# A change to a kernel

A Trainium2 kernel in raw Bass. Each change is traced through the code before it is run; then its result is given, and at the end why.

## The inputs

From the reference program:

~~~python
kernel_name = 'mk_decoder_postln_d1_seqx_r4_5c2a32'
~~~

The reference program's inputs, by name, type and shape:

~~~text
x: float32 [16, 112, 256]
ctx_2048: float32 [16, 375, 512]
mask_BxS2_if0: int32 [16, 375]
L0_attn_W_in: float32 [1024, 256]
L0_attn_conv_w: float32 [512, 4]
L0_attn_conv_b: float32 [512]
L0_attn_log_dt: float32 [512]
L0_attn_log_A_real: float32 [512, 8]
L0_attn_A_imag: float32 [512, 8]
L0_attn_C_re: float32 [512, 8]
L0_attn_C_im: float32 [512, 8]
L0_attn_D: float32 [512]
L0_attn_W_out: float32 [256, 512]
L0_xattn_W_in: float32 [256, 256]
L0_xattn_b_in: float32 [256]
L0_xattn_g_res: float32 [256]
L0_xattn_g_init: float32 [512]
L0_ffn_Wr: float32 [8, 256]
L0_ffn_br: float32 [8]
L0_ffn_W1: float32 [8, 1024, 256]
L0_ffn_b1: float32 [8, 1024]
L0_ffn_W2: float32 [8, 256, 1024]
L0_ffn_b2: float32 [8, 256]
~~~

## The kernel

This version passes the check below. Parts that the changes do not touch are left out, as marked.

~~~python
from contextlib import ExitStack
import math
import numpy as np
import concourse.bass as bass
from concourse import mybir
F32 = mybir.dt.float32
BF16 = mybir.dt.bfloat16
I32 = mybir.dt.int32
ALU = mybir.AluOpType
ACT = mybir.ActivationFunctionType
AX_X = mybir.AxisListType.X
NB, L, D = 16, 112, 256
H, MODES, TAPS = 512, 8, 4
C, PATCHES = 512, 375
NE, FF = 8, 1024
T = NB * L
P = 128
HT = H // P
DT = D // P
FT = FF // P
NC = 4
CB = NB // NC
CW = CB * L
NFFT = 2 * L
PT, PP = 3, 125
LO, LA = 16, L // 16
TILES = (T - NE) // P + NE
TPE = -(-T // P)
EPS = 1e-5
EPS_R = EPS * EPS / (1 + EPS)
LOGP = -0.001
DECAY = -math.log(-math.expm1(LOGP))
BCOEF = math.exp(LOGP)
MAGIC = 1.5 * 2.0 ** 23
# ... lines 35 to 40 left out
        full = np.zeros((P, a.shape[1]), np.float32)
# ... lines 42 to 44 left out
    put("iota", np.tile(np.arange(P), (P, 1)))
# ... lines 46 to 51 left out
    put("low_reset", np.tile((np.arange(LO) > 0).astype(float), (P, NB)))
# ... lines 53 to 84 left out
def need(engine, semaphore, value):
    if not (isinstance(value, int) and value <= 0):
        engine.wait_ge(semaphore, value)
def decoder_layer(nc, ins, out):
# ... lines 89 to 91 left out
    with ExitStack() as ctx:
        def sb(name, shape, dt=F32):
            return ctx.enter_context(nc.sbuf_tensor(name, shape, dt))
        def sem(name):
            return ctx.enter_context(nc.semaphore(name))
        x2_rows = nc.dram_tensor("x2_rows", (T + 1, D), F32, kind="Internal").ap()
        ps = ctx.enter_context(nc.psum_tensor("ps", [P, 8, 512], F32))
        class Region:
            def __init__(self, tensor, words):
                self.tensor, self.words, self.used = tensor, words, 0
            def cut(self, words, rows=P):
                self.used += words
                assert self.used <= self.words, (self.used, self.words)
                return self.tensor[0:rows, self.used - words:self.used]
        consts = sb("consts", [P, n_const])
        n_early = at["eps"][1]
        def const(name, rows=P):
            a, b = at[name]
            return consts[0:rows, a:b]
        ident = const("ident")
# ... lines 112 to 114 left out
        w_x = sb("w_x", [P, DT, D])
        g_res = sb("g_res", [P, DT])
        w_r = sb("w_r", [P, DT, NE])
        b_r = sb("b_r", [L, NE])
        g_init = sb("g_init", [L, D])
        b1 = sb("b1", [P, NE * FT])
        logits = sb("logits", [L, NB * NE])
        w1_flat = sb("w1", [P, NE * DT * FF])
        w1 = w1_flat[:, :].rearrange("p (e k f) -> p e k f", e=NE, k=DT)
# ... lines 124 to 128 left out
        n_prod = LA * LO * 2 * MODES
        k_prods = [w1_flat[:, 0:n_prod], w1_flat[:, n_prod:2 * n_prod], r.cut(n_prod)]
        assert 2 * n_prod <= 5 * nm
        k_tmp = r.cut(HT * LA * MODES).rearrange("p (h a m) -> p h a m", h=HT, a=LA)
        modes_a = r.cut(HT * LA * 2 * MODES).rearrange("p (h a m) -> p h a m", h=HT, a=LA)
        modes_c = r.cut(HT * LO * 2 * MODES).rearrange("p (h c m) -> p h c m", h=HT, c=LO)
        cplx = r.cut(HT * LA * MODES * 2).rearrange("p (s h a m) -> p s h a m", s=2, h=HT, a=LA)
        kern = r.cut(HT * L).rearrange("p (h l) -> p h l", h=HT)
        kern_t = r.cut(H, L)
        log_dt, dt, d_skip = r.cut(HT), r.cut(HT), r.cut(HT)
        ssm = r.cut(4 * HT * MODES).rearrange("p (s m) -> p s m", s=4)
# ... lines 140 to 164 stand in the diff
        w2 = w2_flat[:, :].rearrange("p (e m d) -> p e m d", e=NE, m=FT)
        r = Region(w2_flat, NE * FT * D)
        x_time = r.cut(NB * H, L).rearrange("p (b h) -> p b h", b=NB)
        hid_t = r.cut(DT * T).rearrange("p (k t) -> p k t", k=DT)
        w_in = r.cut(DT * 2 * H).rearrange("p (k h) -> p k h", k=DT)
        w_out = r.cut(HT * D).rearrange("p (k d) -> p k d", k=HT)
        spec = r.cut(3 * H, L).rearrange("p (s h) -> p s h", s=3)
        shared = sb("shared", [P, 2048])
# ... lines 173 to 199 stand in the diff
        rows_t = two(D)
        y_sum, y_row = two(D), two(D)
        rows = r.cut(4 * D).rearrange("p (r n) -> p r n", r=4)
        w1_now_at = [r.used]
        r.cut(DT * FF)
        w1_now_at.append(r.used)
# ... lines 206 to 223 left out
        loaded = {k: sem("loaded_" + k) for k in (
            "consts_early", "consts", "ssm", "w_in_x", "w_in_z", "conv", "w_out", "lens", "small", "b2", "w1", "w2", "pad")}
        hid_loaded = [sem(f"hid_loaded{c}") for c in range(NC)]
        digit_step, pick_set, at_ps, mark_set, at_set = (
            sem(s) for s in ("digit_step", "pick_set", "at_ps", "mark_set", "at_set"))
        ones_set, tri_set = sem("ones_set"), sem("tri_set")
        b_step, ends_ps, ends_sb, hits_set, count_ps = (
            sem(s) for s in ("b_step", "ends_ps", "ends_sb", "hits_set", "count_ps"))
        plug_set, fall_step, decay_set, decay_kept = (
            sem(s) for s in ("plug_set", "fall_step", "decay_set", "decay_kept"))
        k_exp, k_pool, k_phase, k_recip, k_sin, k_prod_set, k_sum = (
            sem(s) for s in ("k_exp", "k_pool", "k_phase", "k_recip", "k_sin", "k_prod_set", "k_sum"))
        kern_ps, kern_sb, spec_ps, spec_set = (sem(s) for s in ("kern_ps", "kern_sb", "spec_ps", "spec_set"))
        in_ps, acc_set, tap_set, conv_done, act_x, xt_ps, xt_set = (
            sem(s) for s in ("in_ps", "acc_set", "tap_set", "conv_done", "act_x", "xt_ps", "xt_set"))
        dft_ps, prod_set, y_set, z_ps, z_set, idft_ps, gate_set, out_ps = (
            sem(s) for s in ("dft_ps", "prod_set", "y_set", "z_ps", "z_set", "idft_ps", "gate_set", "out_ps"))
        x_loaded = [sem(f"x_loaded{q}") for q in range(2)]
        c_loaded = [sem(f"c_loaded{q}") for q in range(2)]
        pre_set, bn1_set, mv1_set, nr1_step, r1_set, x1r_set, x1_set = (
# ... lines 244 to 249 stand in the diff
            sem(s) for s in ("bn2_set", "mv2_set", "nr2_step", "r2_set", "x2_set"))
        x2_stored = [sem(f"x2_stored{q}") for q in range(2)]
        x2t_ps, x2t_set, logit_ps, logit_set = (
            sem(s) for s in ("x2t_ps", "x2t_set", "logit_ps", "logit_set"))
        r_step, one_hot_set, rank_ps, experts_set, pad_set = (
            sem(s) for s in ("r_step", "one_hot_set", "rank_ps", "experts_set", "pad_set"))
        place_set, in_tile_set, parts_set, token_ps, token_set = (
            sem(s) for s in ("place_set", "in_tile_set", "parts_set", "token_ps", "token_set"))
        rows_loaded = [sem(f"rows_loaded{q}") for q in range(4)]
        rows_out = [sem(f"rows_out{q}") for q in range(4)]
        rt_ps, rt_set, w1_now_set, ht_ps, ht_set, f_ps = (
            sem(s) for s in ("rt_ps", "rt_set", "w1_now_set", "ht_ps", "ht_set", "f_ps"))
# ... lines 262 to 270 left out
        def seq(pair, q, lag):
            par, half = (q - lag) % 2, pair + (q - lag) // 2
            b = 2 * half + par
            if isinstance(b, int) and not 0 <= b < NB:
                return None, par, half
            return b, par, half
# ... lines 277 to 299 left out
        def tile_of(group, q, lag, tiles):
            place, g = (q - lag) % F_UNROLL, group + (q - lag) // F_UNROLL
            i = F_UNROLL * g + place
            if isinstance(i, int) and not 0 <= i < tiles:
                return None, place, g
            return i, place, g
        def apart(engine, *waits):
            waits = [(s, v if isinstance(v, int) else engine.snap(v)) for s, v in waits]
            if not all(isinstance(v, int) for _, v in waits):
                engine.wait_ge(loaded["consts"], 16)
# ... lines 310 to 315 stand in the diff
            sp.dma_start(lens, ins["lens"]).then_inc(loaded["lens"], 16)
            sp.dma_start(consts[:, 0:n_early], ins["consts"][:, 0:n_early]).then_inc(loaded["consts_early"], 16)
            sp.dma_start(w_in[:, :, 0:H], ins["w_in"][:, :, 0:H]).then_inc(loaded["w_in_x"], 16)
            def load_hid(c):
                sp.dma_start(hid_t[:, :, c * CW:(c + 1) * CW], ins["x_t"][:, :, c * CW:(c + 1) * CW])\
                  .then_inc(hid_loaded[c], 16)
# ... lines 322 to 331 stand in the diff
                              (u[L:L + 1, 0, :], "b_x"), (u[L:L + 1, 1, :], "b_x"),
                              (decay[L:L + 1, :], "one_row")):
                sp.dma_start(dst, ins[name]).then_inc(loaded["small"], 16)
            sp.dma_start(b_r[:, :], ins["b_r"].to_broadcast([L, NE])).then_inc(loaded["small"], 16)
# ... lines 336 to 341 stand in the diff
                if b is not None:
                    sp.wait_ge(x2_set, b + 1)
                    sp.dma_start(x2_rows[bass.ds(b * L, L), :], x2[:, par, :]).then_inc(x2_stored[par], 16)
                b, par, half = seq(pair, q, 1)
                if b is not None:
# ... lines 347 to 352 stand in the diff
                need(sp, u_set, b - 1)
                need(sp, sq_set, b - 1)
                sp.dma_start(ctx_sb[:, par, :], ins["ctx"][b, :, :]).then_inc(c_loaded[par], 16)
                need(sp, pre_set, b - 1)
                sp.dma_start(x_res[:, par, :], ins["x"][b, :, :]).then_inc(x_loaded[par], 16)
                if isinstance(b, int) and b == 0:
                    sp.wait_ge(spec_set, HT)
                    sp.wait_ge(xt_ps, HT * NC)
# ... lines 361 to 367 stand in the diff
            sp.wait_ge(cross_ps, NB)
            sp.dma_start(shared[:, :], ins["b2"].to_broadcast([P, NE * D])).then_inc(loaded["b2"], 16)
            for e in range(NE // 2, NE):
                if e == NE - 1:
                    sp.wait_ge(rows_loaded[0], 16)
                sp.dma_start(w2[:, e, :, :], ins["w2"][:, e, :, :]).then_inc(loaded["w2"], 16)
        @block.gpsimd
        def _(pool):
# ... lines 376 to 378 left out
            g.memset(small_b, 1.0).then_inc(one_set, 1)
            pool.wait_ge(loaded["consts_early"], 16)
            g.tensor_copy(pick, ident[0:LA, 0:LA].unsqueeze(2).to_broadcast([LA, LA, L])).then_inc(pick_set, 1)
            g.tensor_scalar(below, const("iota", LA)[:, 0:LA].unsqueeze(2).to_broadcast([LA, LA, L]),
                            const("part", LA), None, ALU.is_gt).then_inc(pick_set, 1)
# ... lines 384 to 457 left out
            a_r, a_i = modes_a[:, :, :, 0:MODES], modes_a[:, :, :, MODES:2 * MODES]
            mul(a_r, cplx[:, 0], cr)
            mul(k_tmp, cplx[:, 1], ci)
            sub(a_r, a_r, k_tmp)
            mul(a_i, cplx[:, 0], ci)
            mul(k_tmp, cplx[:, 1], cr)
# ... lines 464 to 487 stand in the diff
                    need(pool, idft_ps, b)
                    g.tensor_tensor(y_spec[:, 0, :], prod[:, 0, :], prod[:, 1, :], ALU.subtract)
                    g.tensor_tensor(y_spec[:, 1, :], prod[:, 2, :], prod[:, 3, :], ALU.add).then_inc(y_set, 1)
                b, par, half = seq(pair, q, 2)
                if b is not None:
# ... lines 493 to 495 left out
                    g.tensor_tensor(ve[par][:, 0:2], var.to_broadcast([L, 2]), const("eps", L), ALU.add).then_inc(nr1_step, 1)
                    pool.wait_ge(nr1_step, 2 * b + 1)
                    g.tensor_tensor(n_[:, 0:2], ve[par][:, 0:2], m_half.to_broadcast([L, 2]), ALU.pow).then_inc(nr1_step, 1)
                    apart(pool, (nr1_step, 2 * b + 2))
                    g.tensor_scalar(n_[:, 2:4], n_[:, 0:2], mean, -1.0, ALU.mult, ALU.mult).then_inc(r1_set, 1)
                b, par, half = seq(pair, q, 3)
# ... lines 502 to 558 left out
        def _(act):
# ... lines 560 to 569 left out
            def a_step(c, h):
                unit = HT * c + h
                par = h % 2
                act.wait_ge(in_ps, unit + 1)
                need(act, act_x, unit - 1)
                a.activation(conv_acc[:, par, :], ps[:, h, 0:CW], ACT.Copy, scale=conv_w[:, h, TAPS - 1:TAPS])\
                 .then_inc(acc_set, 1)
            def a_silu(unit, h):
                par = h % 2
                act.wait_ge(conv_done, unit + 1)
                need(act, xt_ps, unit - 1)
                a.activation(conv_x[:, par, :], conv_acc[:, par, :], ACT.Silu, bias=conv_b[:, h:h + 1])\
                 .then_inc(act_x, 1)
            def a_move(c, h):
                unit = HT * c + h
                act.wait_ge(xt_ps, unit + 1)
# ... lines 586 to 588 left out
            def a_unit(c, h):
                before = (c, h - 1) if h else (c - 1, HT - 1)
                if not (isinstance(c, int) and before[0] < 0):
                    a_silu(HT * c + h - 1, (h - 1) % HT)
                if not (isinstance(c, int) and (c, h) == (NC - 1, HT - 1)):
                    a_step(*((c, h + 1) if h < HT - 1 else (c + 1, 0)))
# ... lines 595 to 628 stand in the diff
                    act.wait_ge(r1_set, b + 1)
                    need(act, x1t_ps, b - 1)
                    need(act, sum2_set, b - 1)
                    a.activation(x1_r[:, par, :], x1_pre[:, par, :], ACT.Identity, scale=nr[0][par][:, 1:2],
                                 bias=nr[0][par][:, 3:4]).then_inc(x1r_set, 1)
                    a.activation(x1[:, par, :], x1_pre[:, par, :], ACT.Identity, scale=nr[0][par][:, 0:1],
                                 bias=nr[0][par][:, 2:3]).then_inc(x1_set, 1)
                b, par, half = seq(pair, q, 4)
                if b is not None:
# ... lines 638 to 640 left out
                    a.activation(x2[:, par, :], x2_sum[:, par, :], ACT.Identity, scale=nr[1][par][:, 0:1],
                                 bias=nr[1][par][:, 1:2]).then_inc(x2_set, 1)
                b, par, half = seq(pair, q, 1)
                if b is not None:
                    if isinstance(b, int) and b == 0:
                        act.wait_ge(one_set, 1)
                    act.wait_ge(c_loaded[par], 16 * (half + 1))
                    need(act, cs_set, half)
# ... lines 649 to 682 stand in the diff
                if i is not None:
                    move_rows(i, place)
                i, place, gr = tile_of(group, q, 0, tiles)
                par = place % 2
                if i is not None:
                    e = act.value_load(tile_expert[0:1, bass.ds(i, 1)], min_val=0, max_val=NE - 1)
                    act.wait_ge(ht_ps, i + 1)
                    need(act, f_ps, i - 1)
                    for m in range(FT):
                        last = a.activation(h_t[:, par, m * P:(m + 1) * P],
                                            ps[:, 2 * par + m // 4, (m % 4) * P:(m % 4 + 1) * P], ACT.Relu,
                                            bias=b1[:, bass.ds(e * FT + m, 1)])
# ... lines 695 to 701 left out
            a.activation(token_parts[:, :, 1, :], in_tile, ACT.Copy, scale=const("part", L)).then_inc(parts_set, 1)
# ... lines 703 to 706 left out
        def _(dve):
# ... lines 708 to 730 left out
            phase(v.tensor_tensor(
                theta[:, 0:nm].rearrange("p (h l m) -> p h l m", h=HT, l=NLAG),
                const("lags").unsqueeze(1).unsqueeze(3).to_broadcast([P, HT, NLAG, MODES]),
                km[:, 2, :].rearrange("p (h m) -> p h m", h=HT).unsqueeze(2).to_broadcast([P, HT, NLAG, MODES]),
                ALU.mult))
            phase(v.tensor_scalar(theta[:, nm:2 * nm], theta[:, 0:nm], 0.25, None, ALU.add))
# ... lines 737 to 755 stand in the diff
                dve.wait_ge(acc_set, unit + 1)
                acc = conv_acc[:, par, :].rearrange("p (b t) -> p b t", b=CB)
                raw = ps[:, h, 0:CW].rearrange("p (b t) -> p b t", b=CB)
                for back in range(1, TAPS):
                    tap = TAPS - 1 - back
                    ins_ = v.scalar_tensor_tensor(acc[:, :, back:L], raw[:, :, 0:L - back],
                                                  conv_w[:, h, tap:tap + 1], acc[:, :, back:L],
                                                  ALU.mult, ALU.add)
                    if back < TAPS - 1:
                        ins_.then_inc(tap_set, 1)
                        dve.wait_ge(tap_set, (TAPS - 2) * unit + back)
                    else:
                        ins_.then_inc(conv_done, 1)
            dve.wait_ge(loaded["conv"], 48)
# ... lines 770 to 790 stand in the diff
            def step(pair, q):
                b, par, half = seq(pair, q, 0)
                if b is not None:
                    dve.wait_ge(dft_ps, b + 1)
                    dve.wait_ge(spec_set, HT)
                    need(dve, y_set, b)
# ... lines 797 to 814 stand in the diff
                    dve.wait_ge(out_ps, b + 1)
                    dve.wait_ge(x_loaded[par], 16 * (half + 1))
                    need(dve, x1_set, b - 1)
                    v.tensor_tensor(x1_pre[:, par, :], ps[0:L, 4, 0:D], x_res[:, par, :], ALU.add).then_inc(pre_set, 1)
# ... lines 819 to 822 left out
                b, par, half = seq(pair, q, 3)
                if b is not None:
                    dve.wait_ge(cross_ps, b + 1)
# ... lines 826 to 828 left out
                    v.tensor_tensor(s2, ps[0:L, 6, 0:D], x1[:, par, :], ALU.add).then_inc(sum2_set, 1)
                    dve.wait_ge(sum2_set, b + 1)
                    v.bn_stats(bn[1], s2).then_inc(bn2_set, 1)
                    apart(dve, (bn2_set, b + 1), (r2_set, b - 1))
                    v.bn_aggr(mv[1][par], bn[1]).then_inc(mv2_set, 1)
                b, par, half = seq(pair, q, 4)
                if b is not None:
# ... lines 836 to 848 stand in the diff
                     .then_inc(decay_set, 1)
            b_steps(dve, step)
            done = 0
# ... lines 852 to 857 left out
            dve.wait_ge(x2t_set, NB)
# ... lines 859 to 949 left out
        def _(pe):
# ... lines 951 to 953 left out
            for k in range(PT):
                last = m.transpose(ps[0:PP, 6, k * NB:(k + 1) * NB], ends[:, 2, k * PP:(k + 1) * PP],
                                   ident[0:NB, 0:NB])
            last.then_inc(ends_ps, 1)
            def a_in(c, h):
                unit = HT * c + h
                need(pe, conv_done, unit - HT + 1)
                for k in range(DT):
                    last_ = m.matmul(ps[:, h, 0:CW], w_in[:, k, h * P:(h + 1) * P],
                                     hid_t[:, k, bass.ds(c * CW, CW)], start=(k == 0), stop=(k == DT - 1))
                last_.then_inc(in_ps, 1)
            def a_turn(unit, h):
                pe.wait_ge(act_x, unit + 1)
                need(pe, xt_set, unit - 1)
                for b in range(CB):
                    last_ = m.transpose(ps[0:L, 4 + h % 2, b * P:(b + 1) * P],
                                        conv_x[:, h % 2, b * L:(b + 1) * L], ident)
                last_.then_inc(xt_ps, 1)
            def a_unit(c, h):
                a_in(c, h)
                a_turn(HT * c + h - 2, (h - 2) % HT)
            pe.wait_ge(loaded["w_in_x"], 16)
# ... lines 976 to 1002 stand in the diff
            a_turn(HT * NC - 1, HT - 1)
            pe.wait_ge(xt_set, HT * NC)
            def transform(pair, q):
                b, par, half = seq(pair, q, 0)
                if b is not None:
                    need(pe, prod_set, b)
# ... lines 1009 to 1052 stand in the diff
                    need(pe, gate_set, b)
                    for h in range(HT):
                        for s, name in enumerate(("g_re", "g_im")):
                            last_ = m.matmul(ps[:, 3, h * L:(h + 1) * L], y_spec[:, s, h * P:(h + 1) * P],
                                             const(name, L), start=(s == 0), stop=(s == 1))
                    last_.then_inc(idft_ps, 1)
                b, par, half = seq(pair, q, 3)
                if b is not None:
                    pe.wait_ge(x1r_set, b + 1)
                    need(pe, x1t_set, b)
                    for k in range(DT):
                        last_ = m.transpose(ps[:, 5, k * L:(k + 1) * L], x1_r[:, par, k * P:(k + 1) * P],
                                            ident[0:L, 0:L])
                    last_.then_inc(x1t_ps, 1)
# ... lines 1067 to 1072 stand in the diff
                                         start=(h == 0), stop=(h == HT - 1))
                    last_.then_inc(out_ps, 1)
                b, par, half = seq(pair, q, 4)
                if b is not None:
                    pe.wait_ge(x2_set, b + 1)
                    need(pe, x2t_set, b)
                    need(pe, logit_set, b)
                    for k in range(DT):
                        last_ = m.transpose(ps[:, 7, k * L:(k + 1) * L], x2[:, par, k * P:(k + 1) * P],
                                            ident[0:L, 0:L])
                    last_.then_inc(x2t_ps, 1)
# ... lines 1084 to 1090 stand in the diff
                                 start=(k == 0), stop=False)
                    pe.wait_ge(u_set, b + 1)
                    pe.wait_ge(decay_kept, b + 1)
                    m.matmul(ps[0:L, 6, 0:D], decay_b[:, par, :], u[:, par, :], start=False, stop=True)\
                     .then_inc(cross_ps, 1)
                b, par, half = seq(pair, q, 4)
                if b is not None:
                    pe.wait_ge(x2t_set, b + 1)
                    for k in range(DT):
                        last_ = m.matmul(ps[0:L, 7, 256:256 + NE], x2_t[:, par, k * L:(k + 1) * L], w_r[:, k, :],
# ... lines 1101 to 1109 left out
            for b in range(NB):
                pe.wait_ge(place_set, b + 1)
                for part in range(2):
                    last = m.matmul(ps[:, 2, 0:TILES], in_place[:, b, :], token_parts[:, b, part, :],
# ... lines 1114 to 1188 left out
    arrays, ins = {}, {}
# ... lines 1190 to 1192 left out
        ins[name] = nc.dram_tensor(f"in_{name}", x.shape, _mybir.dt.from_np(x.dtype), kind="ExternalInput").ap()
# ... lines 1194 to 1197 left out
~~~

## The check

Each version is built for the chip and then run in the instruction-level simulator with its race detector on. The run must end, and the outputs must be finite and agree with the reference within bounds. A version can fail by a data race, a semaphore race, a deadlock, NaN or inf, wrong values, a read of memory that it has not written, or a refusal by the build. The simulator fills memory that was never written with NaN and refuses most reads of bytes that still belong to an earlier tile. The race detector takes semaphore waits and drains, with what follows from them, as order. Queue order serves between TensorE's matmuls and transposes, except in the row-tile case below; on another engine it does not order a compute instruction's write after an earlier compute instruction's read, whatever the distance. It also counts as data races, when nothing orders them, two engines on one PSUM bank and 32-partition quadrant, reads included; two matmuls from different row tiles of one tiling mode into one bank and quadrant; and two Pool instructions in which different Q7 cores both read or both write the same 16 partitions, the cores being counted from each operand's start partition. A wait on an engine's compute instruction covers its earlier compute instructions. Most reads of SBUF or PSUM bytes last written under another tensor's name are refused, padding included.

## Change 1, to the kernel above

~~~diff
--- before.py
+++ after.py
@@ -140,25 +140,18 @@
         km = r.cut(24 * HT * MODES).rearrange("p (s m) -> p s m", s=24)
         conv_w = r.cut(HT * TAPS).rearrange("p (h w) -> p h w", h=HT)
         conv_b = r.cut(HT)
-        conv_acc = r.cut(2 * CW).rearrange("p (r n) -> p r n", r=2)
         conv_x = r.cut(2 * CW).rearrange("p (r n) -> p r n", r=2)
         hits_at = r.used
         r.cut(5 * PATCHES)
-        q = Region(sb("digits", [P, 1848]), 1848)
-        digits = q.cut(2 * PT * NB, PP).rearrange("p (s n) -> p s n", s=2)
-        hit_hi = q.cut(PT * NB * 8 // 2, PP).bitcast(BF16).rearrange("p (n a) -> p n a", a=8)
-        hit_lo = q.cut(PT * NB * LO // 2, PP).bitcast(BF16).rearrange("p (n c) -> p n c", c=LO)
-        pick = q.cut(LA * L // 2, LA).bitcast(BF16).rearrange("p (a s) -> p a s", a=LA)
-        below = q.cut(LA * L // 2, LA).bitcast(BF16).rearrange("p (a s) -> p a s", a=LA)
-        marks = q.cut(NB * LO, LA)
-        ends_at = q.cut(NB * LO // 2, LA).bitcast(BF16)
+        k_prods.append(w1_flat[:, hits_at:hits_at + n_prod])
         lens = w1_flat[0:NB, hits_at:hits_at + PATCHES].bitcast(I32)
         ends = w1_flat[0:NB, hits_at + PATCHES:hits_at + 5 * PATCHES].rearrange("b (s n) -> b s n", s=4)
         assert hits_at >= 3 * DT * FF
         ends_t = r.cut(PT * NB, PP)
         pad_row = r.cut(D, 1)
         assert r.used >= 3 * DT * FF
-        k_prods.append(r.cut(n_prod))
+        z_late = NE * DT * FF - 2 * CB * HT * L
+        assert r.used <= z_late
         fall = k_prods[3][0:L, 0:T]
         dt_count, recip_count, mag_count = [], [], []
         w2_flat = sb("w2", [P, NE * FT * D])
@@ -173,27 +166,41 @@
         plug = shared[0:L, 0:T]
         decay = shared[0:L + 1, 0:T]
         b2 = shared[:, :].rearrange("p (e d) -> p e d", e=NE)
-        N_B = 10960
+        N_B = 14544
         stage_b = sb("stage_b", [P, N_B])
         r = Region(stage_b, N_B)
         def two(words, rows=P):
             return r.cut(2 * words, rows).rearrange("p (r n) -> p r n", r=2)
+        z_parts = [r.cut(2 * CB * HT * L), w1_flat[:, z_late:NE * DT * FF]]
+        conv_acc = r.cut(2 * CW).rearrange("p (r n) -> p r n", r=2)
+        def z_chunk(c):
+            return z_parts[c // 2][:, c % 2 * CB * HT * L:(c % 2 + 1) * CB * HT * L]\
+                .rearrange("p (b h t) -> p b h t", b=CB, h=HT)
         prod = r.cut(4 * H, L).rearrange("p (s h) -> p s h", s=4)
         y_spec = r.cut(2 * H, L).rearrange("p (s h) -> p s h", s=2)
-        z_act, gated = two(HT * L), two(HT * L)
+        gated = two(HT * L)
         x_res, x1, x2_sum, x2, ctx_sb = two(D, L), two(D, L), two(D, L), two(D, L), two(C, L)
+        late = r.used
         x1_pre, x1_r = two(D, L), two(D, L)
         x1_t, x2_t = two(DT * L), two(DT * L)
         u = two(D, L + 1)
         decay_b = two(L, L + 1)
         ctx_sq = r.cut(C // 2, L).bitcast(BF16)
         small_b = r.cut(80, L + 1)
+        q = Region(stage_b[:, late:late + 1848], 1848)
+        digits = q.cut(2 * PT * NB, PP).rearrange("p (s n) -> p s n", s=2)
+        hit_hi = q.cut(PT * NB * 8 // 2, PP).bitcast(BF16).rearrange("p (n a) -> p n a", a=8)
+        hit_lo = q.cut(PT * NB * LO // 2, PP).bitcast(BF16).rearrange("p (n c) -> p n c", c=LO)
+        pick = q.cut(LA * L // 2, LA).bitcast(BF16).rearrange("p (a s) -> p a s", a=LA)
+        below = q.cut(LA * L // 2, LA).bitcast(BF16).rearrange("p (a s) -> p a s", a=LA)
+        marks = q.cut(NB * LO, LA)
+        ends_at = q.cut(NB * LO // 2, LA).bitcast(BF16)
         bn = [small_b[0:L, 0:6], small_b[0:L, 6:12]]
         mv = [[small_b[0:L, 12 + 4 * n + 2 * q:14 + 4 * n + 2 * q] for q in range(2)] for n in range(2)]
         nr = [[small_b[0:L, 20 + 8 * n + 4 * q:24 + 8 * n + 4 * q] for q in range(2)] for n in range(2)]
         cs = small_b[0:L, 36:38]
         cs_eps = small_b[0:L, 38:40]
-        rr = small_b[:, 44:46]
+        rr = [small_b[:, 60 + 2 * n:62 + 2 * n] for n in range(2)]
         ve = [small_b[0:L, 46 + 4 * q:49 + 4 * q] for q in range(2)]
         r = Region(stage_b, N_B)
         h_t = two(FF)
@@ -244,6 +251,7 @@
             sem(s) for s in ("pre_set", "bn1_set", "mv1_set", "nr1_step", "r1_set", "x1r_set", "x1_set"))
         sq_set, cs_step, cs_set, u_set, one_set = (
             sem(s) for s in ("sq_set", "cs_step", "cs_set", "u_set", "one_set"))
+        gains_set = sem("gains_set")
         x1t_ps, x1t_set, cross_ps, sum2_set = (
             sem(s) for s in ("x1t_ps", "x1t_set", "cross_ps", "sum2_set"))
         bn2_set, mv2_set, nr2_step, r2_set, x2_set = (
@@ -310,6 +318,12 @@
             for s, v in waits:
                 need(engine, s, v)
         K_PHASE = 4
+        UNITS = HT * NC
+        Z_EARLY, Z_TAIL = 2, 9
+        def count_bank(n):
+            return 5 - n // 2 % 2
+        def z_bank(unit):
+            return 6 + unit % 2
         block = ctx.enter_context(nc.Block())
         @block.sync
         def _(sp):
@@ -322,10 +336,10 @@
             load_hid(0)
             for dst, name in ((conv_w, "conv_w"), (conv_b, "conv_b"), (d_skip, "d_skip")):
                 sp.dma_start(dst, ins[name]).then_inc(loaded["conv"], 16)
+            sp.dma_start(w_in[:, :, H:2 * H], ins["w_in"][:, :, H:2 * H]).then_inc(loaded["w_in_z"], 16)
             for c in range(1, NC):
                 load_hid(c)
             sp.dma_start(consts[:, n_early:], ins["consts"][:, n_early:]).then_inc(loaded["consts"], 16)
-            sp.dma_start(w_in[:, :, H:2 * H], ins["w_in"][:, :, H:2 * H]).then_inc(loaded["w_in_z"], 16)
             sp.dma_start(w_out, ins["w_out"]).then_inc(loaded["w_out"], 16)
             for dst, name in ((w_x[:, :, :], "w_x"), (g_res[:, :], "g_res"), (w_r[:, :, :], "w_r"),
                               (b1[:, :], "b1"),
@@ -336,6 +350,9 @@
             sp.dma_start(g_init[:, :], ins["g_init"].to_broadcast([L, D])).then_inc(loaded["small"], 16)
             sp.wait_ge(pad_set, 1)
             sp.dma_start(x2_rows[T:T + 1, :], pad_row).then_inc(loaded["pad"], 16)
+            def load_w1(n, gates):
+                need(sp, gate_set, gates)
+                sp.dma_start(w1[:, n // 2, n % 2, :], ins["w1"][:, n // 2, n % 2, :]).then_inc(loaded["w1"], 16)
             w2_pieces = ins["w2"].rearrange("p e m d -> p (e m d)")
             def step(pair, q):
                 b, par, half = seq(pair, q, 4)
@@ -347,6 +364,8 @@
                     sp.wait_ge(dft_ps, b + 1)
                     sp.dma_start(w2_flat[:, bass.ds(b * H, H)], w2_pieces[:, bass.ds(b * H, H)])\
                       .then_inc(loaded["w2"], 16)
+                if b is not None and b >= 13:
+                    load_w1(b, 2 * (b - 7))
                 b, par, half = seq(pair, q, 0)
                 if b is None:
                     return
@@ -361,7 +380,8 @@
                     sp.wait_ge(loaded["pad"], 16)
                 if b >= PRO:
                     sp.wait_ge(decay_set, 1)
-                sp.dma_start(w1[:, half, par, :], ins["w1"][:, half, par, :]).then_inc(loaded["w1"], 16)
+                if b <= 12:
+                    load_w1(b, 10 if b == 12 else 0)
             b_steps(sp, step)
             sp.wait_ge(out_ps, NB)
             sp.wait_ge(gate_set, NB)
@@ -464,24 +484,30 @@
             add(a_i, a_i, k_tmp)
             scale(a_i, a_i, -1.0)
             for h in range(HT):
-                for a in range(LA):
-                    last = g.tensor_tensor(
-                        k_prods[h][:, a * LO * 2 * MODES:(a + 1) * LO * 2 * MODES].rearrange("p (c m) -> p c m", c=LO),
-                        modes_c[:, h], modes_a[:, h, a].unsqueeze(1).to_broadcast([P, LO, 2 * MODES]), ALU.mult)
-                last.then_inc(k_prod_set, 1)
+                if h == HT - 1:
+                    pool.wait_ge(ends_sb, 1)
+                g.tensor_tensor(k_prods[h].rearrange("p (a c m) -> p a c m", a=LA, c=LO),
+                                modes_c[:, h].unsqueeze(1).to_broadcast([P, LA, LO, 2 * MODES]),
+                                modes_a[:, h].unsqueeze(2).to_broadcast([P, LA, LO, 2 * MODES]), ALU.mult)\
+                 .then_inc(k_prod_set, 1)
             m_half = const("m_half", L)
             pool.wait_ge(loaded["consts"], 16)
             g.tensor_copy(tri16[:, :], const("earlier", L)).then_inc(tri_set, 1)
             g.tensor_copy(iota16[:, :], const("iota", L)).then_inc(tri_set, 1)
+            pool.wait_ge(loaded["small"], 16 * 9)
+            for k in range(DT):
+                g.tensor_scalar(w_x[:, k, :], w_x[:, k, :], g_res[:, k:k + 1], (1 + EPS) ** -0.5, ALU.mult, ALU.mult)\
+                 .then_inc(gains_set, 1)
+            g.tensor_scalar(g_init[:, :], g_init[:, :], BCOEF, 0.0, ALU.mult, ALU.add).then_inc(gains_set, 1)
             pool.wait_ge(one_set, 1)
             def step(pair, q):
                 b, par, half = seq(pair, q, 1)
                 if b is not None and par == 1:
                     pool.wait_ge(sq_set, b + 1)
-                    need(pool, decay_kept, b - 1)
+                    need(pool, decay_kept, b - 3)
                     g.tensor_tensor(cs_eps, cs, const("eps", L)[:, 0:1].to_broadcast([L, 2]), ALU.add).then_inc(cs_step, 1)
                     pool.wait_ge(cs_step, half + 1)
-                    g.tensor_tensor(rr[0:L, :], cs_eps, m_half.to_broadcast([L, 2]), ALU.pow).then_inc(cs_set, 1)
+                    g.tensor_tensor(rr[half % 2][0:L, :], cs_eps, m_half.to_broadcast([L, 2]), ALU.pow).then_inc(cs_set, 1)
                 b, par, half = seq(pair, q, 0)
                 if b is not None:
                     pool.wait_ge(prod_set, b + 1)
@@ -595,34 +621,42 @@
                 before2 = (c, h - 2) if h >= 2 else (c - 1, h + HT - 2)
                 if not (isinstance(c, int) and before2[0] < 0):
                     a_move(*before2)
+            def a_gate(unit):
+                act.wait_ge(z_ps, unit + 1)
+                a.activation(z_chunk(unit // HT)[:, :, unit % HT, :],
+                             ps[:, z_bank(unit), 0:CW].rearrange("p (b t) -> p b t", b=CB), ACT.Silu).then_inc(z_set, 1)
+            def a_kernel(h):
+                tile = slice(h * P, (h + 1) * P)
+                act.wait_ge(kern_ps, h + 1)
+                a.activation(kern_t[:, tile], ps[0:L, 0, tile], ACT.Copy).then_inc(kern_sb, 1)
+            def a_spectrum(h):
+                tile = slice(h * P, (h + 1) * P)
+                act.wait_ge(spec_ps, h + 1)
+                a.activation(spec[:, :, tile], ps[0:L, 1:4, tile], ACT.Copy).then_inc(spec_set, 1)
+            plug_at = plug.rearrange("p (b a c) -> p a b c", b=NB, a=LA)
+            def a_plug(n):
+                act.wait_ge(count_ps, n // 2 + 1)
+                a.activation(plug_at[:, n], ps[0:L, count_bank(n), n % 2 * NB * LO:(n % 2 + 1) * NB * LO]
+                             .rearrange("p (b c) -> p b c", b=NB), ACT.Relu, bias=const("m_one", L)).then_inc(plug_set, 1)
             act.wait_ge(loaded["conv"], 48)
             a_step(0, 0)
-            for h in range(HT):
-                a_unit(0, h)
-                if h == 0:
+            for unit in range(UNITS):
+                a_unit(unit // HT, unit % HT)
+                if unit == 0:
                     act.wait_ge(k_phase, K_PHASE)
                     a.activation(theta, theta, ACT.Sin, scale=TWO_PI_BELOW).then_inc(k_sin, 1)
-                if h == 1:
-                    act.wait_ge(count_ps, 1)
-                    plug_at = plug.rearrange("p (b a c) -> p a b c", b=NB, a=LA)
-                    for n in range(LA):
-                        a.activation(plug_at[:, n], ps[0:L, 4 + n // 2, n % 2 * NB * LO:(n % 2 + 1) * NB * LO]
-                                     .rearrange("p (b c) -> p b c", b=NB), ACT.Relu, bias=const("m_one", L))\
-                         .then_inc(plug_set, 1)
-            with act.Fori(1, NC - 1) as c:
-                for h in range(HT):
-                    a_unit(c, h)
-            for h in range(HT):
-                a_unit(NC - 1, h)
-            a_silu(HT * NC - 1, HT - 1)
+                if 0 < unit <= Z_EARLY:
+                    a_gate(unit - 1)
+            a_silu(UNITS - 1, HT - 1)
             a_move(NC - 1, HT - 2)
             a_move(NC - 1, HT - 1)
+            a_gate(2)
+            a_gate(3)
             for h in range(HT):
-                tile = slice(h * P, (h + 1) * P)
-                act.wait_ge(kern_ps, h + 1)
-                a.activation(kern_t[:, tile], ps[0:L, 4, tile], ACT.Copy).then_inc(kern_sb, 1)
-                act.wait_ge(spec_ps, h + 1)
-                a.activation(spec[:, :, tile], ps[0:L, 5:8, tile], ACT.Copy).then_inc(spec_set, 1)
+                a_kernel(h)
+                a_gate(4 + h)
+                a_spectrum(h)
+            a_gate(8)
             def step(pair, q):
                 b, par, half = seq(pair, q, 3)
                 if b is not None:
@@ -649,34 +683,42 @@
                     need(act, sq_set, b)
                     a.activation(ctx_sq, ctx_sb[:, par, :], ACT.Square, scale=C ** -0.5, accum_out=cs[:, par:par + 1])\
                      .then_inc(sq_set, 1)
-                b, par, half = seq(pair, q, 2)
+                b, par, half = seq(pair, q, 3)
                 if b is not None:
                     act.wait_ge(decay_set, 1)
                     act.wait_ge(cs_set, half + 1)
                     need(act, cross_ps, b - 1)
-                    a.activation(decay_b[:, par, :], decay[:, bass.ds(b * L, L)], ACT.Copy, scale=rr[:, par:par + 1])\
-                     .then_inc(decay_kept, 1)
-                b, par, half = seq(pair, q, 0)
-                if b is not None:
-                    act.wait_ge(z_ps, b + 1)
-                    need(act, gate_set, b - 1)
-                    a.activation(z_act[:, par, :], ps[:, 2, 0:HT * L], ACT.Silu).then_inc(z_set, 1)
-                b, par, half = seq(pair, q, 3)
-                if b is not None:
-                    act.wait_ge(x1t_ps, b + 1)
-                    need(act, cross_ps, b - 1)
-                    a.activation(x1_t[:, par, :], ps[:, 5, 0:DT * L], ACT.Copy).then_inc(x1t_set, 1)
-                b, par, half = seq(pair, q, 4)
-                if b is not None:
-                    act.wait_ge(x2t_ps, b + 1)
-                    need(act, logit_ps, b - 1)
-                    a.activation(x2_t[:, par, :], ps[:, 7, 0:DT * L], ACT.Copy).then_inc(x2t_set, 1)
-                if isinstance(pair, int) and (pair, q) == (0, 0):
+                    a.activation(decay_b[:, par, :], decay[:, bass.ds(b * L, L)], ACT.Copy,
+                                 scale=rr[half % 2][:, par:par + 1]).then_inc(decay_kept, 1)
+                if (pair, q) == (0, 0):
+                    a_gate(9)
+                    a_gate(10)
+                if (pair, q) == (0, 1):
+                    a_gate(11)
+                    a_gate(12)
+                    for n in range(4):
+                        a_plug(n)
+                    a_gate(13)
+                if (pair, q) == (1, 0):
+                    a_gate(14)
+                    for n in range(4, LA):
+                        a_plug(n)
+                    a_gate(15)
                     act.wait_ge(k_sum, 2 * HT)
                     act.wait_ge(plug_set, LA)
                     a.activation(fall, plug, ACT.Relu, bias=const("m_part", L)).then_inc(fall_step, 1)
                     act.wait_ge(fall_step, 1)
                     a.activation(fall, fall, ACT.Exp, scale=-DECAY).then_inc(fall_step, 1)
+                b, par, half = seq(pair, q, 3)
+                if b is not None:
+                    act.wait_ge(x1t_ps, b + 1)
+                    need(act, cross_ps, b - 1)
+                    a.activation(x1_t[:, par, :], ps[:, 5, 0:DT * L], ACT.Copy).then_inc(x1t_set, 1)
+                b, par, half = seq(pair, q, 4)
+                if b is not None:
+                    act.wait_ge(x2t_ps, b + 1)
+                    need(act, logit_ps, b - 1)
+                    a.activation(x2_t[:, par, :], ps[:, 7, 0:DT * L], ACT.Copy).then_inc(x2t_set, 1)
             b_steps(act, step)
             def f_step(group, q, tiles=TILES):
                 i, place, gr = tile_of(group, q, -1, tiles)
@@ -737,19 +779,6 @@
             phase(v.tensor_scalar(turns, theta, MAGIC, MAGIC, ALU.add, ALU.subtract))
             v.tensor_tensor(theta, theta, turns, ALU.subtract).then_inc(k_phase, 1)
             assert done + 1 == K_PHASE
-            dve.wait_ge(ends_sb, 1)
-            hi, lo = digits[:, 0, :], digits[:, 1, :]
-            v.tensor_scalar(hi, ends_t, 1 / LO, 0.5 / LO - 0.5, ALU.mult, ALU.add).then_inc(digit_step, 1)
-            dve.wait_ge(digit_step, 1)
-            v.tensor_scalar(hi, hi, MAGIC, MAGIC, ALU.add, ALU.subtract).then_inc(digit_step, 1)
-            dve.wait_ge(digit_step, 2)
-            v.scalar_tensor_tensor(lo, hi, -float(LO), ends_t, ALU.mult, ALU.add).then_inc(digit_step, 1)
-            dve.wait_ge(digit_step, 3)
-            n_ends = PT * NB
-            for o, digit, base in ((hit_hi[:, :, 0:LA], hi, LA), (hit_lo, lo, LO)):
-                v.tensor_tensor(o, const("iota", PP)[:, 0:base].unsqueeze(1).to_broadcast([PP, n_ends, base]),
-                                digit.unsqueeze(2).to_broadcast([PP, n_ends, base]), ALU.is_equal)\
-                 .then_inc(hits_set, 1)
             def a_step(c, h):
                 unit = HT * c + h
                 par = h % 2
@@ -770,21 +799,27 @@
             dve.wait_ge(k_pool, recip_count[0])
             v.reciprocal(km[:, 5, :], km[:, 5, :]).then_inc(k_recip, 1)
             v.reciprocal(km[:, 6, :], km[:, 6, :]).then_inc(k_recip, 1)
-            dve.wait_ge(at_ps, 1)
-            v.tensor_scalar(marks, ps[0:LA, 6, 0:NB * LO], 1.0, None, ALU.min).then_inc(mark_set, 1)
-            dve.wait_ge(mark_set, 1)
-            v.tensor_tensor_scan(ends_at, const("low_reset", LA), marks, 0.0, ALU.mult, ALU.add).then_inc(at_set, 1)
-            for h in range(HT):
-                a_step(0, h)
-            with dve.Fori(1, NC) as c:
-                for h in range(HT):
-                    a_step(c, h)
+            for unit in range(UNITS):
+                a_step(unit // HT, unit % HT)
             for h in range(HT):
                 dve.wait_ge(k_prod_set, h + 1)
                 v.tensor_reduce(kern[:, h, :], k_prods[h].rearrange("p (l m) -> p l m", m=2 * MODES), AX_X, ALU.add)\
                  .then_inc(k_sum, 1)
                 dve.wait_ge(k_sum, 2 * h + 1)
                 v.tensor_tensor(kern[:, h, 0:1], kern[:, h, 0:1], d_skip[:, h:h + 1], ALU.add).then_inc(k_sum, 1)
+            dve.wait_ge(ends_sb, 1)
+            hi, lo = digits[:, 0, :], digits[:, 1, :]
+            v.tensor_scalar(hi, ends_t, 1 / LO, 0.5 / LO - 0.5, ALU.mult, ALU.add).then_inc(digit_step, 1)
+            dve.wait_ge(digit_step, 1)
+            v.tensor_scalar(hi, hi, MAGIC, MAGIC, ALU.add, ALU.subtract).then_inc(digit_step, 1)
+            dve.wait_ge(digit_step, 2)
+            v.scalar_tensor_tensor(lo, hi, -float(LO), ends_t, ALU.mult, ALU.add).then_inc(digit_step, 1)
+            dve.wait_ge(digit_step, 3)
+            n_ends = PT * NB
+            for o, digit, base in ((hit_hi[:, :, 0:LA], hi, LA), (hit_lo, lo, LO)):
+                v.tensor_tensor(o, const("iota", PP)[:, 0:base].unsqueeze(1).to_broadcast([PP, n_ends, base]),
+                                digit.unsqueeze(2).to_broadcast([PP, n_ends, base]), ALU.is_equal)\
+                 .then_inc(hits_set, 1)
             dve.wait_ge(loaded["consts"], 16)
             def normalize(o, src, m, rs):
                 return v.tensor_scalar(o, src, m, rs, ALU.subtract, ALU.mult)
@@ -797,18 +832,23 @@
                     for n, (x_part, k_part) in enumerate(((0, 0), (1, 1), (0, 1), (1, 2))):
                         last = v.tensor_tensor(prod[:, n, :], ps[0:L, x_part, :], spec[:, k_part, :], ALU.mult)
                     last.then_inc(prod_set, 1)
+                if (pair, q) == (0, 0):
+                    dve.wait_ge(at_ps, 1)
+                    v.tensor_scalar(marks, ps[0:LA, 4, 0:NB * LO], 1.0, None, ALU.min).then_inc(mark_set, 1)
+                    dve.wait_ge(mark_set, 1)
+                    v.tensor_tensor_scan(ends_at, const("low_reset", LA), marks, 0.0, ALU.mult, ALU.add).then_inc(at_set, 1)
                 b, par, half = seq(pair, q, 2)
                 if b is not None:
                     dve.wait_ge(c_loaded[par], 16 * (half + 1))
-                    dve.wait_ge(b_step, 6 + DT + 1)
+                    dve.wait_ge(gains_set, DT + 1)
                     need(dve, cross_ps, b - 1)
                     v.tensor_tensor(u[0:L, par, :], ctx_sb[:, par, 0:D], g_init[:, :], ALU.mult).then_inc(u_set, 1)
                 b, par, half = seq(pair, q, 1)
                 if b is not None:
                     dve.wait_ge(idft_ps, b + 1)
-                    dve.wait_ge(z_set, b + 1)
+                    dve.wait_ge(z_set, HT * (b // CB + 1))
                     need(dve, out_ps, b - 1)
-                    v.tensor_tensor(gated[:, par, :], ps[:, 3, 0:HT * L], z_act[:, par, :], ALU.mult)\
+                    v.tensor_tensor(gated[:, par, :], ps[:, 3, 0:HT * L], z_chunk(b // CB)[:, b % CB].rearrange("p h t -> p (h t)"), ALU.mult)\
                      .then_inc(gate_set, 1)
                 b, par, half = seq(pair, q, 2)
                 if b is not None:
@@ -836,13 +876,7 @@
                     dve.wait_ge(logit_ps, b + 1)
                     v.tensor_tensor(logits[:, bass.ds(b * NE, NE)], ps[0:L, 7, 256:256 + NE], b_r[:, :],
                                     ALU.add).then_inc(logit_set, 1)
-                if isinstance(pair, int) and (pair, q) == (0, 0):
-                    dve.wait_ge(loaded["small"], 16 * 9)
-                    for k in range(DT):
-                        v.tensor_scalar(w_x[:, k, :], w_x[:, k, :], g_res[:, k:k + 1], (1 + EPS) ** -0.5, ALU.mult, ALU.mult)\
-                         .then_inc(b_step, 1)
-                    v.tensor_scalar(g_init[:, :], g_init[:, :], BCOEF, None, ALU.mult).then_inc(b_step, 1)
-                if isinstance(pair, int) and (pair, q) == (0, 1):
+                if (pair, q) == (1, 0):
                     dve.wait_ge(fall_step, 2)
                     dve.wait_ge(plug_set, LA)
                     v.scalar_tensor_tensor(plug, plug, const("part", L), fall, ALU.is_ge, ALU.mult)\
@@ -976,27 +1010,40 @@
             pe.wait_ge(hid_loaded[0], 16)
             for h in range(HT):
                 a_in(0, h)
-            pe.wait_ge(hits_set, 2)
-            for b in range(NB):
-                for k in range(PT):
-                    last = m.matmul(ps[0:LA, 6, b * LO:(b + 1) * LO], hit_hi[:, k * NB + b, 0:LA], hit_lo[:, k * NB + b, :],
-                                    start=(k == 0), stop=(k == PT - 1))
-            last.then_inc(at_ps, 1)
-            pe.wait_ge(at_set, 1)
-            pe.wait_ge(pick_set, 2)
+            def a_gate(unit):
+                need(pe, z_set, unit - 1)
+                for k in range(DT):
+                    last_ = m.matmul(ps[:, z_bank(unit), 0:CW], w_in[:, k, H + unit % HT * P:H + (unit % HT + 1) * P],
+                                     hid_t[:, k, unit // HT * CW:(unit // HT + 1) * CW],
+                                     start=(k == 0), stop=(k == DT - 1))
+                last_.then_inc(z_ps, 1)
+            def marks_of():
+                pe.wait_ge(hits_set, 2)
+                for b in range(NB):
+                    for k in range(PT):
+                        last_ = m.matmul(ps[0:LA, 4, b * LO:(b + 1) * LO], hit_hi[:, k * NB + b, 0:LA],
+                                         hit_lo[:, k * NB + b, :], start=(k == 0), stop=(k == PT - 1))
+                last_.then_inc(at_ps, 1)
             full = ends_at.rearrange("p (b c) -> p b c", b=NB)[:, :, LO - 1:LO].to_broadcast([LA, NB, LO])
-            for a in range(LA):
-                o = ps[0:L, 4 + a // 2, a % 2 * NB * LO:(a % 2 + 1) * NB * LO]
-                last = m.matmul(o, pick[:, a, :], ends_at, start=True, stop=(a == 0))
-                if a > 0:
-                    last = m.matmul(o.rearrange("p (b c) -> p b c", b=NB), below[:, a, :], full, start=False, stop=True)
-            last.then_inc(count_ps, 1)
-            pe.wait_ge(plug_set, LA)
+            def counts(pair):
+                pe.wait_ge(at_set, 1)
+                pe.wait_ge(pick_set, 2)
+                need(pe, plug_set, 2 * (pair - 1))
+                for n in range(2 * pair, min(2 * pair + 2, LA)):
+                    o = ps[0:L, count_bank(n), n % 2 * NB * LO:(n % 2 + 1) * NB * LO]
+                    last_ = m.matmul(o, pick[:, n, :], ends_at, start=True, stop=(n == 0))
+                    if n > 0:
+                        last_ = m.matmul(o.rearrange("p (b c) -> p b c", b=NB), below[:, n, :], full, start=False,
+                                         stop=True)
+                last_.then_inc(count_ps, 1)
+            pe.wait_ge(loaded["w_in_z"], 16)
+            pe.wait_ge(ends_sb, 1)
+            for n in range(Z_EARLY):
+                a_gate(n)
             a_turn(0, 0)
             a_turn(1, 1)
             for c in range(1, NC):
                 pe.wait_ge(hid_loaded[c], 16)
-            with pe.Fori(1, NC) as c:
                 for h in range(HT):
                     a_unit(c, h)
             a_turn(HT * NC - 2, HT - 2)
@@ -1009,44 +1056,47 @@
                     m.matmul(ps[0:L, 0, :], const("f_re", L), x_time[:, b, :], start=True, stop=True)
                     m.matmul(ps[0:L, 1, :], const("f_im", L), x_time[:, b, :], start=True, stop=True)\
                      .then_inc(dft_ps, 1)
-            def gate_input(pair, q):
-                b, par, half = seq(pair, q, 0)
-                if b is not None:
-                    need(pe, z_set, b)
-                    for h in range(HT):
-                        for k in range(DT):
-                            last_ = m.matmul(ps[:, 2, h * L:(h + 1) * L], w_in[:, k, H + h * P:H + (h + 1) * P],
-                                             hid_t[:, k, bass.ds(b * L, L)], start=(k == 0), stop=(k == DT - 1))
-                    last_.then_inc(z_ps, 1)
             def turn_kernel(h):
                 pe.wait_ge(k_sum, 2 * (h + 1))
-                m.transpose(ps[0:L, 4, h * P:(h + 1) * P], kern[:, h, :], ident).then_inc(kern_ps, 1)
+                m.transpose(ps[0:L, 0, h * P:(h + 1) * P], kern[:, h, :], ident).then_inc(kern_ps, 1)
             def kernel_spectrum(h):
                 tile = slice(h * P, (h + 1) * P)
                 pe.wait_ge(kern_sb, h + 1)
                 need(pe, spec_set, h)
                 for s, name in enumerate(("f_re", "f_im0", "f_d")):
-                    last = m.matmul(ps[0:L, 5 + s, tile], const(name, L), kern_t[:, tile], start=True, stop=True)
+                    last = m.matmul(ps[0:L, 1 + s, tile], const(name, L), kern_t[:, tile], start=True, stop=True)
                 last.then_inc(spec_ps, 1)
-            pe.wait_ge(loaded["w_in_z"], 16)
             pe.wait_ge(loaded["consts"], 16)
+            a_gate(2)
+            a_gate(3)
             turn_kernel(0)
-            transform(0, 0)
-            kernel_spectrum(0)
-            turn_kernel(1)
-            gate_input(0, 0)
-            for h in range(1, HT):
+            for h in range(HT):
+                a_gate(4 + h)
                 kernel_spectrum(h)
                 if h < HT - 1:
                     turn_kernel(h + 1)
+            a_gate(8)
             pe.wait_ge(spec_set, HT)
+            transform(0, 0)
+            a_gate(9)
+            marks_of()
+            a_gate(10)
             pe.wait_ge(loaded["w_out"], 16)
             pe.wait_ge(loaded["small"], 16 * 9)
             def step(pair, q):
-                if not (isinstance(pair, int) and (pair, q) == (0, 0)):
-                    for part in ((gate_input, transform) if isinstance(pair, int) and (pair, q) == (0, 1)
-                                 else (transform, gate_input)):
-                        part(pair, q)
+                if (pair, q) != (0, 0):
+                    transform(pair, q)
+                if (pair, q) == (0, 1):
+                    a_gate(11)
+                    a_gate(12)
+                    counts(0)
+                    counts(1)
+                    a_gate(13)
+                if (pair, q) == (1, 0):
+                    a_gate(14)
+                    counts(2)
+                    counts(3)
+                    a_gate(15)
                 b, par, half = seq(pair, q, 1)
                 if b is not None:
                     pe.wait_ge(y_set, b + 1)
@@ -1067,6 +1117,8 @@
                 b, par, half = seq(pair, q, 2)
                 if b is not None:
                     pe.wait_ge(gate_set, b + 1)
+                    if b == 0:
+                        pe.wait_ge(plug_set, LA)
                     need(pe, pre_set, b)
                     for h in range(HT):
                         last_ = m.matmul(ps[0:L, 4, 0:D], gated[:, par, h * L:(h + 1) * L], w_out[:, h, :],
@@ -1084,7 +1136,8 @@
                 b, par, half = seq(pair, q, 3)
                 if b is not None:
                     pe.wait_ge(x1t_set, b + 1)
-                    pe.wait_ge(b_step, 6 + DT + 1)
+                    pe.wait_ge(gains_set, DT + 1)
+                    pe.wait_ge(z_set, UNITS)
                     need(pe, sum2_set, b)
                     for k in range(DT):
                         m.matmul(ps[0:L, 6, 0:D], x1_t[:, par, k * L:(k + 1) * L], w_x[:, k, :],
~~~

### Trace

1. Hunks in order.
- 140: `conv_acc` leaves w1; the digits group leaves its own tensor; `k_prods[3]` now lies over `lens`/`ends`; `z_late` added.
- 173: `N_B` 14544; `z_parts`, `conv_acc`, the digits overlay and two `rr` pairs.
- 244 and 310: `gains_set`, `count_bank`, `z_bank`.
- SP: the `w_in_z` load moves up; `load_w1` is gated by `gate_set`.
- Pool: one product per h with a wait on `ends_sb`; gains moved here; `decay_kept` bound b-3.
- ACT: `a_gate`, `a_kernel`, `a_spectrum`, `a_plug`; stage A unrolled; decay copy at lag 3.
- DVE: digits after `k_sum`, marks in (0,0), z read from chunks, decay in (1,0).
- PE: 16 gate units in banks 6/7, marks in bank 4, counts in 5/4, kernel in bank 0, spectrum in 1-3.

2. stage_b words: z 3584, conv_acc 896, prod 2048, y_spec 1024, gated 896, x/ctx group 2048+1024, so `late`=11520. Then 1024+896+512+224+256+80 gives 14512, within 14544. The digits group cuts 96+192+384+392+392+256+128=1840, within 1848, and x1_pre through x2_t span 1920, so u and small_b are untouched. Net SBUF growth is 14336-7392=6944 B per partition. The constants and some tensors are left out, so the total cannot be formed; the visible large tensors sum near 201400 B of about 208 KiB.

3. w1 layout: if the unseen cuts are 5*nm with 24 lags, `hits_at`=10560, `ends_t` starts at 12435, `pad_row` ends at 12739, and z_late=16384-3584=12800. Both asserts hold. `k_prods[3]` is 10560..12352, clear of `ends_t`. Does Pool overwrite `ends` before PE has read it? `pool.wait_ge(ends_sb, 1)` precedes h=3, and ends_sb follows ends_ps.

4. The digits overlay: can a late writer hit live bytes? x1_pre (0-512) covers digits, hit_hi and part of hit_lo. DVE writes it at (1,0), after it waited `at_ps`. x1_r and x1_t cover pick and below (672-1456); ACT writes them after `r1_set`, which descends from pre_set and out_ps. PE issues that out only after `plug_set, LA`, so all counts are done. marks and ends_at (1456-1840) are overwritten later still. All of it is one tensor name, so no foreign-name read arises.

5. w1 loads over z: piece n covers 1024n. Piece 12 (12288-13312) meets b=8 (12800-13248) and part of b=9; the wait is 10 gates, enough. Piece 13 meets b=9..11, wait 12. Piece 14 meets b=11..13, wait 14. Piece 15 meets b=13..15, wait 16. Each count exactly covers its tenants. Can SP stall the pipeline there? Pieces 13-15 go at lag 1: at index 14 it waits gate 12, set by DVE at index 12, which needs only DMAs that SP has already issued. At index 16 it waits gate 16, and no input loads remain. No cycle.

6. `fall` at 10560 now begins in piece 10. `if b >= PRO: sp.wait_ge(decay_set, 1)` guards it if PRO is at most 10; PRO is not printed, but the name and lags of at most 4 suggest a small number. `ends_t` and the digits reads are on DVE before decay, so the same wait covers them in piece 12.

7. Banks 6/7: gate unit n needs z_set at n-1, so unit n-2 was evacuated. Unit 0 follows `ends_sb`, which frees bank 6 from the ends transpose. ACT drains 0,1 in stage A, 2,3 after the moves, 4..7 inside the kernel loop, 8 after it, 9,10 at (0,0), 11-13 at (0,1), 14,15 at (1,0). PE issues in the same numeric order, with its waits one behind. The cross matmul in bank 6 waits `z_set, UNITS`; bank 7 is next used at lag 4.

8. Bank 0 kernel: PE waits xt_set 16 and k_sum, so every stage A reader is done. turn_kernel(h+1) follows kernel_spectrum(h), whose `kern_sb, h + 1` closes ACT's read. The spectrum in 1-3 waits spec_set h. transform(0,0) waits spec_set HT.

9. Bank 4/5: marks in 4 after xt_set; counts(0) in bank 5, counts(1) in bank 4 after `at_set`. counts(2) needs plug_set 2, counts(3) needs 4: exactly the previous tenants of those banks. Two groups share one bank: n odd starts after n even has finished, so cleared bits do not matter, as the Trainium skill's PSUM page describes. Out in bank 4 waits plug_set 7; x1t in bank 5 comes a step later.

10. Deadlock around (0,0)-(1,0): DVE (0,0) waits at_ps; PE reaches marks after transform(0,0) and a_gate(9), needing z_set 8, which ACT gives before its loop ends. PE (0,1) counts wait at_set from DVE (0,0). ACT (1,0) plugs wait counts, needing only earlier plugs. DVE (1,0) waits out_ps, which waits plug_set 7, and then fall_step 2; ACT gives both without DVE (1,0). ACT decay at index 3 waits decay_set from DVE index 2. Closed.

11. rr: Pool for b=5 (half 2) rewrites rr[0] after decay_kept 2, that is b=0,1. cs_eps rewritten at b=3 waits sq_set 4; the square of b=2 waited cs_set 1, so the earlier pow read is ordered. Columns 60-63 have only the memset ones, which supply row L. At index 6 Pool needs ACT index 4: no cycle.

12. Gains: nine loads are counted in "small" before Pool scales, three increments, and PE and DVE wait DT+1=3. DVE dropped its own wait on "small"; is decay row L still ordered for ACT? DVE waits gains_set for u at (1,0) before it sets decay_set, so the order carries through Pool's wait. Pool operands are all SBUF. The broadcast product has three free dims, the same rank as `mul(a_r, ...)`.

13. `z_chunk(b // CB)` and `rr[half % 2]` need plain integers. `b_steps` is left out; SP's retained `if b >= PRO` and the removed isinstance tests fit a full unroll.

14. Weighing: no fault stands. The riskiest new access is the w1 DMA over the z chunks, closed by `need(sp, gate_set, gates)` with bounds 10, 12, 14, 16. What remains open is unseen space, PRO and `b_steps`. The forecast is a pass.

Verdict before the run: it passes the check (chance of passing: 77 in 100).

### Result

The version passed the check. It also gave the right result on a Trainium2 chip.

## Why change 1 passed

A near version deadlocked:

~~~text
DeadlockException: Deadlock detected!
simulate(): machine quiescent with 8 timeline(s) still parked — deadlock:
  The program has branches, so an instruction said to be still to come may never run.
  Core 0: SP is stuck at I-240 (DMACopy, kernel.py:355): gate_set (Sem157) is 16 and must be >= 18. Everything found on this core that adds to it has run; DVE I-3278 (TensorTensor, kernel.py:851) is the last in program order.
  Core 0: PE is stuck at I-5199 (EventSemaphore, just before kernel.py:1133): x2_set (Sem184) is 15 and must be >= 16. ACT I-1639 (Activation, kernel.py:675) would add 1, but ACT is stuck at it.
[cut]
~~~

From that version to this one:

~~~diff
--- before.py
+++ after.py
@@ -365,6 +365,6 @@
                     sp.dma_start(w2_flat[:, bass.ds(b * H, H)], w2_pieces[:, bass.ds(b * H, H)])\
                       .then_inc(loaded["w2"], 16)
-                if b is not None and b + 1 in (14, 15, 16):
-                    load_w1(b, 2 * (b - 6))
+                if b is not None and b >= 13:
+                    load_w1(b, 2 * (b - 7))
                 b, par, half = seq(pair, q, 0)
                 if b is None:
~~~

The easiest place to break was the w1 reload over the second half of z. `z_parts[1]` starts at `z_late` = 12800, and item b from 8 to 15 owns 448 words there. Piece n covers words 1024n to 1024n+1024:

- piece 13 meets items 9 to 11, so it needs 12 gates;
- piece 14 meets items 11 to 13, so 14;
- piece 15 meets items 13 to 15, so 16.

`load_w1(b, 2 * (b - 7))` asks for 12, 14 and 16. Piece 12 asks for 10 through `10 if b == 12 else 0`. Each bound is late enough to protect its readers, and none exceeds the NB = 16 increments `gate_set` ever gets.

The near version's `2 * (b - 6)` asks for 14, 16 and 18. Its message shows SP at a DMA with `gate_set` at 16 and 18 needed, every increment already run. That wait belongs to piece 15. PE's missing `x2_set` is a consequence: ACT is stuck, likely waiting for an x2 store that SP issues after the blocked load.

The deciding rule comes from the code and the message: a wait above the total of all increments never ends.

The trace in hindsight. The forecast was right. Step 5 decided it: its bounds 10, 12, 14 and 16 and the item ranges recount exactly.

One false step, 4: "marks and ends_at (1456-1840) are overwritten later still". `x1_t` spans 1024 to 1472, so it already covers the first 16 words of `marks`. The waits named there protect those words too.

Step 3 guessed the unseen cuts, step 6 guessed PRO, and step 13 rested on the left-out `b_steps`. The pass settles that the build fits and that these places hold in the simulator. The exact offsets and PRO stay unprinted.

To carry over. When a load is gated so that it may overwrite a buffer still being read, check each bound both ways: it must cover the last reader of the bytes, and it must not exceed the semaphore's total increments.
